# A change to a kernel

A Trainium2 kernel in Tile. Each change is traced through the code before it is run; then its result is given, and at the end why.

## The kernel

This version passes the check below. Parts that the changes do not touch are left out, as marked.

~~~python
from contextlib import ExitStack
import concourse.bass as bass
import concourse.tile as tile
from concourse import mybir
from concourse.masks import make_identity
from concourse._compat import with_exitstack
# ... lines 7 to 12 stand in the diff
LN_EPS = 1e-5
ATT_EPS = 1e-6
# ... lines 15 to 20 stand in the diff
    ctx: ExitStack,
    tc: tile.TileContext,
    x: bass.AP,
    wq: bass.AP,
    bq: bass.AP,
    wk: bass.AP,
    bk: bass.AP,
    wv: bass.AP,
    bv: bass.AP,
    gamma: bass.AP,
    w_gate: bass.AP,
    w_up: bass.AP,
    w_down: bass.AP,
    out: bass.AP,
):
    nc = tc.nc
    B, C, L = x.shape
    FF = w_gate.shape[0]
    P = 128
    T = 2
    GT = T * P
    NG = C // GT
    N = B * NG
    KC = L // P
    NB = FF // 64
    HF = T * FF
    NIC = HF // P
    CB = P // BLK
    NS = NIC + T * L // P
    I32 = mybir.dt.int32
    U16 = mybir.dt.uint16
    ctx.enter_context(tc.manual_schedule())
    const = ctx.enter_context(tc.tile_pool(name="const", bufs=1))
    small = ctx.enter_context(tc.tile_pool(name="small", bufs=3))
# ... lines 55 to 62 stand in the diff
    def group_of(t: bass.AP, n: int) -> bass.AP:
        b, g = divmod(n, NG)
        return t[b, g * GT : (g + 1) * GT, :].rearrange("(p t) d -> p t d", t=T)
# ... lines 66 to 84 stand in the diff
                w[p0 : p0 + 64, 0 : nb * L].rearrange("p (j k) -> p j k", k=L),
                part[rows, :].rearrange("(j p) k -> p j k", p=64),
            )
        wgu_n.append(w)
        load_x(len(wgu_n))
    wqk_n = const.tile([P, 2, KC, L], F32, tag="wqk_n", name="wqk_n")
    nc.sync.dma_start(wqk_n[:, 0], wq.rearrange("(t p) k -> p t k", p=P))
    nc.sync.dma_start(wqk_n[:, 1], wk.rearrange("(t p) k -> p t k", p=P))
    wv_sb = const.tile([P, KC, L + 2], F32, tag="wv", name="wv_sb")
# ... lines 94 to 98 left out
    bqk_col = const.tile([P, 2 * KC], F32, tag="bqk", name="bqk_col")
    nc.sync.dma_start(bqk_col[:, 0:KC], bq.rearrange("(c p) -> p c", p=P))
    nc.sync.dma_start(bqk_col[:, KC:], bk.rearrange("(c p) -> p c", p=P))
    nc.sync.dma_start(wv_sb[:, :, P], bv.rearrange("(c p) -> p c", p=P))
# ... lines 103 to 109 stand in the diff
    load_x(5)
    load_x(6)
    ident = const.tile([P, P], F32, tag="ident", name="ident")
# ... lines 113 to 119 stand in the diff
    nc.scalar.activation(small.tile([P, 1], F32, tag="warm", name="warm"), ident[:, 0:1], AF.Silu)
    def largest(sc: bass.AP, src: bass.AP):
        nc.vector.tensor_reduce(
            sc, src.rearrange("p a (n k) -> p a n k", k=BLK), AX.X, ALU.max, apply_absolute_value=True
        )
    def inverse(sc: bass.AP, nm: str, turned=None) -> bass.AP:
        n = sc.shape[1]
        tag = "invw" if turned is None else "inv"
        inv = small.tile([P, NS * CB], F32, tag=tag, name=f"inv_{nm}", bufs=2)[:, 0:n]
        nc.vector.tensor_scalar(sc, sc, 1.0 / 6.0, MIN_SCALE, ALU.mult, ALU.max)
        if turned is None:
            nc.vector.reciprocal(inv, sc)
# ... lines 132 to 199 stand in the diff
        r = small.tile(shape, F32, tag=f"isq_r{shape}", name=f"isq_r_{nm}")
        nc.vector.tensor_scalar(y.bitcast(I32), v.bitcast(I32), 1, None, ALU.logical_shift_right)
        nc.vector.tensor_scalar(
            y.bitcast(I32), y.bitcast(I32), -1.0, float(0x5F3759DF), ALU.mult, ALU.add
        )
        return y, r
    def inv_sqrt_steps(dst: bass.AP, v: bass.AP, y: bass.AP, r: bass.AP):
        for i in range(3):
            nc.gpsimd.tensor_tensor(r, y, y, ALU.mult)
            nc.gpsimd.tensor_tensor(r, r, v, ALU.mult)
            nc.gpsimd.tensor_scalar(r, r, -0.5, 1.5, ALU.mult, ALU.add)
            nc.gpsimd.tensor_tensor(y if i < 2 else dst, y, r, ALU.mult)
    stats, xnt, xqt, hs, gates = {}, {}, {}, {}, {}
    grams, whole, ready = {}, {}, {}
    def statistics(*ns: int):
        ns = [n for n in ns if n < N]
# ... lines 216 to 218 left out
        mv = small.tile([P, 3 * T, 2], F32, tag="mv", name=f"mv_{ns[0]}")[:, 0:K, :]
        st = small.tile([P, 3 * T, 6], F32, tag="bn", name=f"bn_{ns[0]}", bufs=2)[:, 0:K, :]
        for i, n in enumerate(ns):
# ... lines 222 to 225 left out
        ve = small.tile([P, 3 * T], F32, tag="ve", name=f"ve_{ns[0]}", bufs=2)[:, 0:K]
        nc.vector.tensor_scalar(ve, mv[:, :, 1], LN_EPS, None, ALU.add)
        return ns, mv, ve, inv_sqrt_first(ve, f"ln{ns[0]}")
    def deviations(state):
        if state is None:
            return
        ns, mv, ve, first = state
        K = T * len(ns)
        rstd = small.tile([P, 3 * T], F32, tag="rstd", name=f"rstd_{ns[0]}")[:, 0:K]
        shift = small.tile([P, 3 * T], F32, tag="shift", name=f"shift_{ns[0]}")[:, 0:K]
        nc.gpsimd.tensor_scalar(shift, mv[:, :, 0], -1.0, None, ALU.mult)
        inv_sqrt_steps(rstd, ve, *first)
        nc.gpsimd.tensor_tensor(shift, shift, rstd, ALU.mult)
        for i, n in enumerate(ns):
            part = slice(i * T, (i + 1) * T)
            stats[n] = rstd[:, part], shift[:, part]
    def normalize(n: int):
        if n >= N:
            return
        rstd, shift = stats.pop(n)
        for t in range(T):
            nc.scalar.activation(
# ... lines 248 to 250 left out
                scale=rstd[:, t : t + 1],
                bias=shift[:, t : t + 1],
            )
    def evict(dst: bass.AP, src: bass.AP):
        nc.scalar.copy(dst, src)
    def gram_step(n: int):
        if n >= N:
            return
        b, g = divmod(n, NG)
        if g == 0:
            grams[b] = ps_gr.tile([P, 512], F32, tag="gram", name=f"gram_{b}")
        xn = xns[n % len(xns)]
        for t in range(T):
            for c, o in ((0, 0), (1, L + 1)):
                nc.tensor.matmul(
# ... lines 266 to 269 left out
                    stop=(g == NG - 1 and t == T - 1),
                    skip_group_check=True,
                )
    def turn_xn(n: int):
        if n >= N:
            return
        xn = xns[n % len(xns)]
        tp = ps_tp.tile([P, 512], F32, tag="tp", name=f"tp_xn{n}")
        for c in range(KC):
# ... lines 279 to 300 stand in the diff
        scales[n] = small.tile([P, NS * CB], F32, tag="scs", name=f"scs_{n}", bufs=2)[:, 0 : ng * CB]
        sc = scales[n].rearrange("p (b g) -> p g b", b=CB)
        src = hs.pop(n).rearrange("p (t f) -> p t f", t=T)
        largest(sc[:, 0:NIC, :], src)
# ... lines 305 to 316 stand in the diff
        nc.tensor.transpose(tp[0:n, 0:P], sc, ident)
        st = small.tile([P, P], F32, tag="sct", name=f"sct_{key}", bufs=2)
# ... lines 319 to 325 stand in the diff
            .rearrange("(b g) t -> b (g t)", b=CB)
# ... lines 327 to 371 stand in the diff
            hs[n][:, o : o + nb * 64],
            si[:, :nb, :].rearrange("p j f -> p (j f)"),
# ... lines 374 to 398 stand in the diff
    def open_bank(pool, tag: str):
        od = pool.tile([P, 512], F32, tag=tag, name=f"zero_{tag}")
        nc.tensor.matmul(od, zero[:, 0:P], zero, start=True, stop=True)
        opened[tag] = od
    def keep_busy(count: int):
        for _ in range(count):
            nc.tensor.matmul(opened["at"], zero[:, 0:P], zero, start=True, stop=True)
    def preset(n: int, pool=ps_at, tag: str = "at"):
        m_b = whole[n // NG][1]
        ready[n] = pool.tile([P, T, L], F32, tag=tag, name=f"at_{n}")
        nc.scalar.copy(ready[n], m_b.unsqueeze(1).to_broadcast([P, T, L]))
    def attend(n: int):
        M = whole[n // NG][0]
        xt = xnt.pop(n)
        for t in range(T):
            for c in range(KC):
                nc.tensor.matmul(
                    ready[n][:, t, :],
                    xt[:, c, t * P : (t + 1) * P],
                    M[:, c, :],
                    start=False,
                    stop=(c == KC - 1),
                    skip_group_check=True,
                )
    def gated(n: int, od):
        nc.vector.tensor_tensor(gates[n], gates[n], od, ALU.mult)
    def finish(n: int, adder):
        if n < 0:
            return
        gate = gates.pop(n)
        adder.tensor_tensor(gate, gate, x_last.pop(n), ALU.add)
        to_store.append((n, gate))
    to_store = []
    def store():
        while to_store:
            n, gate = to_store.pop()
            nc.sync.dma_start(group_of(out, n), gate)
    def spread_rows(dst: bass.AP, t: bass.AP, nm: str):
        ps = ps_tp.tile([P, 512], F32, tag="tp", name=f"pb_{nm}")
        for c in range(KC):
            nc.tensor.transpose(
                ps[:, c * P : (c + 1) * P], t[:, c : c + 1].to_broadcast([P, P]), ident
            )
        evict(dst, ps[:, 0:L])
    def attention(b: int):
        gram = grams[b]
        S = alg.tile([P, KC, L + 1], F32, tag="S", name=f"S_{b}")
# ... lines 446 to 466 stand in the diff
                nc.tensor.matmul(
                    ps[:, 0 : L + 1],
                    wqkt[:, k, i * P : (i + 1) * P],
                    S[:, k, :],
                    start=(k == 0),
                    stop=(k == KC - 1),
# ... lines 473 to 480 stand in the diff
            nc.vector.scalar_tensor_tensor(
                prod,
# ... lines 483 to 485 left out
                ALU.mult,
                ALU.mult,
                accum_out=n2[:, i : i + 1],
            )
            nc.vector.tensor_copy(ru[:, i : i + 1], ps[:, L : L + 1])
            if s == 0:
# ... lines 492 to 509 stand in the diff
        yield
        ps = ps_tp.tile([P, KC, L], F32, tag="tp", name=f"pq_{b}")
# ... lines 512 to 517 left out
        evict(R, ps)
        yield
        yield
        r_b = alg.tile([P, L], F32, tag="row", name=f"rb_{b}", bufs=2)
        spread_rows(r_b, r[:, 0:KC], f"r{b}")
        ps = ps_od.tile([P, KC, L], F32, tag="od", name=f"pa_{b}")
        for c in range(KC):
            j = slice(L + c * P, L + (c + 1) * P)
            for k in range(KC):
                nc.tensor.matmul(
# ... lines 528 to 535 stand in the diff
            nc.vector.scalar_tensor_tensor(
                G1[:, c, :], r_b, bqk_col[:, i : i + 1], ps[:, c, :], ALU.mult, ALU.add
            )
# ... lines 539 to 544 stand in the diff
            for k in range(KC):
                nc.tensor.matmul(
                    ps[:, 0 : L + 2],
                    G1[:, k, t * P : (t + 1) * P],
                    wv_sb[:, k, :],
                    start=(k == 0),
# ... lines 551 to 559 stand in the diff
                tg[:, t : t + 1], r[:, t : t + 1], ATT_EPS, ps[:, L + 1 : L + 2], ALU.mult, ALU.add
            )
        nc.vector.reciprocal(tg, tg)
        nc.vector.tensor_scalar(tg, tg, gam, None, ALU.mult)
        MT = alg.tile([P, KC, L + 1], F32, tag="Q", name=f"MT_{b}")
        for t, ps in enumerate(pts):
            d = slice(t * (P + 1), t * (P + 1) + P)
            rest = slice(0, P + 1) if t else slice(P, L + 1)
            nc.vector.scalar_tensor_tensor(
                MT[:, t, d], ps[:, d], tg[:, t : t + 1], ident, ALU.mult, ALU.add
            )
            nc.vector.tensor_scalar(MT[:, t, rest], ps[:, rest], tg[:, t : t + 1], None, ALU.mult)
        yield
        ps = ps_tp.tile([P, KC, L], F32, tag="tp", name=f"pM_{b}")
# ... lines 574 to 577 left out
        M = alg.tile([P, KC, L], F32, tag="M", name=f"M_{b}", bufs=2)
        evict(M, ps)
# ... lines 580 to 589 stand in the diff
            tp = ps_tp.tile([P, 512], F32, tag="tp", name=f"tp_gu{j0}_{c}")
            for j in range(nb):
# ... lines 592 to 598 stand in the diff
        H = P // 2
        ends = small.tile([P, KC, P], F32, tag="ends", name="ends", bufs=1)
        w3 = wdz.rearrange("p (t f) -> p t f", t=KC)
        nc.scalar.copy(ends[:, :, 0:H], w3[:, :, FF - H : FF])
        nc.scalar.copy(ends[:, :, H:P], w3[:, :, 0:H])
        nc.gpsimd.memset(wdt[H:P, half, :], 0.0)
        nc.gpsimd.memset(wdt[0:H, half + 1, :], 0.0)
        for i in range(0, NIC - 1, 2):
            tp = ps_tp.tile([P, 512], F32, tag="tp", name=f"tp_d{i}")
            at = [i + k if i + k < half else i + k + 2 for k in range(2)]
            for k in range(2):
                f0 = at[k] * P if at[k] < half else (at[k] - half - 2) * P + H
                for t in range(KC):
                    nc.tensor.transpose(
                        tp[:, k * L + t * P : k * L + (t + 1) * P], w3[:, t, f0 : f0 + P], ident
                    )
            if at[1] == at[0] + 1:
                evict(wdt[:, at[0] : at[0] + 2, :].rearrange("p i n -> p (i n)"), tp)
            else:
                for k in range(2):
                    evict(wdt[:, at[k], :], tp[:, k * L : (k + 1) * L])
            yield
        tp = ps_tp.tile([P, 512], F32, tag="tp", name="tp_d")
        for t in range(KC):
            nc.tensor.transpose(tp[:, t * P : (t + 1) * P], ends[:, t, :], ident)
        evict(wdt[0:H, half, :], tp[0:H, 0:L])
        evict(wdt[H:P, half + 1, :], tp[H:P, 0:L])
        yield
    wqkt = const.tile([P, KC, 2 * L], F32, tag="wqkt", name="wqkt")
    def turn_qk():
        for c in range(KC):
            tp = ps_tp.tile([P, 512], F32, tag="tp", name=f"tp_qk{c}")
            for s in range(2):
                for t in range(KC):
                    o = s * L + t * P
                    nc.tensor.transpose(
                        tp[:, o : o + P], wqk_n[:, s, t, c * P : (c + 1) * P], ident
                    )
            evict(wqkt[:, c, :], tp)
# ... lines 638 to 655 stand in the diff
    wz = rounded(w0, tw)
    normalize(1)
    xz = rounded(s_x, tx)
    turn_gu(0, wz)
    turn_xq(0, xz)
# ... lines 661 to 670 stand in the diff
    keep_busy(5)
    turn_xq(1, rounded(s_x, tx))
    w2 = scale_gu(2, nc.gpsimd)
# ... lines 674 to 685 stand in the diff
    wz = rounded(w2, tw)
    normalize(3)
# ... lines 688 to 694 stand in the diff
    turn_xn(3)
# ... lines 696 to 824 stand in the diff
            moments = statistics(s + 5, s + 6)
# ... lines 826 to 879 stand in the diff
    'L0_attn_Wq',
    'L0_attn_bq',
# ... lines 882 to 891 left out
def kernel(**inputs):
# ... lines 893 to 899 left out
    for name in _INS:
        a = _np.ascontiguousarray(inputs[name])
        arrays[f"in_{name}_dram"] = a
        args.append(nc.dram_tensor(f"in_{name}_dram", a.shape, _mybir.dt.from_np(a.dtype), kind="ExternalInput").ap())
    for i, (shape, dtype) in enumerate(_OUTS):
        dt = _mybir.dt.from_np(_np.dtype(dtype))
        args.append(nc.dram_tensor(f"out_{i}_dram", shape, dt, kind="ExternalOutput").ap())
# ... lines 907 to 911 left out
~~~

## The check

Each version is built for the chip and then run in the instruction-level simulator with its race detector on. The run must end, and the outputs must be finite and agree with the reference within bounds. A version can fail by a data race, a semaphore race, a deadlock, NaN or inf, wrong values, a read of memory that it has not written, or a refusal by the build. The simulator fills memory that was never written with NaN and refuses most reads of bytes that still belong to an earlier tile. Tile gives a tile its slot at its first write; tiles of one tag take their slots in the order in which the code first writes them, while other ready work may be reordered; a deadlock over slots is found when the kernel is built.

## Change 1, to the kernel above

~~~diff
--- before.py
+++ after.py
@@ -7,6 +7,7 @@
 F32 = mybir.dt.float32
 BF16 = mybir.dt.bfloat16
 F16 = mybir.dt.float16
+F32R = mybir.dt.float32r
 AF = mybir.ActivationFunctionType
 ALU = mybir.AluOpType
 AX = mybir.AxisListType
@@ -15,6 +16,8 @@
 MIN_SCALE = 1e-12
 BLK = 16
 F16_EXPONENT = 0x7C00
+SHORT = 1.0 - 2.0**-13
+STEP = 2.0**12
 DOWN = 1.0 - 3 * 2.0**-24
 @with_exitstack
 def kernel_body(
@@ -55,8 +58,8 @@
     tok = ctx.enter_context(tc.tile_pool(name="tok", bufs=1))
     alg = ctx.enter_context(tc.tile_pool(name="alg", bufs=1))
     ps_tp = ctx.enter_context(tc.tile_pool(name="ps_tp", bufs=2, space=bass.MemoryType.PSUM))
-    ps_gu = ctx.enter_context(tc.tile_pool(name="ps_gu", bufs=2, space=bass.MemoryType.PSUM))
-    ps_od = ctx.enter_context(tc.tile_pool(name="ps_od", bufs=2, space=bass.MemoryType.PSUM))
+    ps_gu = ctx.enter_context(tc.tile_pool(name="ps_gu", bufs=3, space=bass.MemoryType.PSUM))
+    ps_od = ctx.enter_context(tc.tile_pool(name="ps_od", bufs=1, space=bass.MemoryType.PSUM))
     dram = ctx.enter_context(tc.tile_pool(name="dram", bufs=2, space=bass.MemoryType.DRAM))
     ps_at = ctx.enter_context(tc.tile_pool(name="ps_at", bufs=1, space=bass.MemoryType.PSUM))
     ps_gr = ctx.enter_context(tc.tile_pool(name="ps_gr", bufs=1, space=bass.MemoryType.PSUM))
@@ -66,19 +69,20 @@
     x_sb = {}
     def load_x(n: int):
         if n < N:
-            xt = tok.tile([P, T, L], F32, tag="x", name=f"x_{n}", bufs=6)
+            xt = tok.tile([P, T, L], F32, tag="x", name=f"x_{n}", bufs=5)
             nc.sync.dma_start(xt, group_of(x, n))
             x_sb[n] = xt
     x_last = {}
-    def reload_x(n: int):
+    def reload_x(n: int, tag: str = "xl"):
         if 0 <= n < N:
-            x_last[n] = tok.tile([P, T, L], F32, tag="xl", name=f"xl_{n}", bufs=3)
+            x_last[n] = tok.tile([P, T, L], F32, tag=tag, name=f"xl_{n}", bufs=2)
             nc.sync.dma_start(x_last[n], group_of(x, n))
     chunks = [(j0, min(4, NB - j0)) for j0 in range(0, NB, 4)]
     wgu_n = []
     load_x(0)
     for j0, nb in chunks:
-        w = tok.tile([P, HF], F32, tag="h", name=f"wgu_n{j0}", bufs=4)
+        tag, bufs = ("h", 3) if len(wgu_n) < 2 else ("hqt", 1)
+        w = tok.tile([P, HF], F32, tag=tag, name=f"wgu_n{j0}", bufs=bufs)
         rows = slice(j0 * 64, (j0 + nb) * 64)
         for p0, part, queue in ((0, w_gate, nc.sync if j0 else nc.scalar), (64, w_up, nc.sync)):
             queue.dma_start(
@@ -103,7 +107,7 @@
     gam = const.tile([P, 1], F32, tag="gam", name="gam")
     nc.sync.dma_start(gam, gamma.partition_broadcast(P))
     load_x(4)
-    wd_n = tok.tile([P, NS * P], F32, tag="se", name="wd_n", bufs=2)[:, 0:HF]
+    wd_n = tok.tile([P, NS * P], F32, tag="se", name="wd_n", bufs=1)[:, 0:HF]
     nc.sync.dma_start(
         wd_n.rearrange("p (t i) -> p t i", t=KC), w_down.rearrange("(t p) i -> p t i", p=P)
     )
@@ -113,7 +117,7 @@
     make_identity(nc, ident)
     nc.gpsimd.memset(wv_sb[:, :, L + 1 : L + 2], 1.0)
     xns = []
-    for i in range(5):
+    for i in range(4):
         xn = const.tile([P, T, L + 1], F32, tag=f"xn{i}", name=f"xn{i}")
         nc.gpsimd.memset(xn[:, :, L : L + 1], 1.0)
         xns.append(xn)
@@ -132,68 +136,59 @@
         else:
             nc.vector.reciprocal(inv.rearrange("p (g b) -> p g b", b=CB), turned)
         return inv
-    def over(src: bass.AP, inv: bass.AP, F: int, kind: str, nm: str, sc=None):
-        a = src.shape[1]
-        most = T * L if kind == "x" else HF
-        tag, bufs = {"x": ("yx", 2), "h": ("yh", 1), "w": ("hqt", 2)}[kind]
-        y = tok.tile([P, most], F32, tag=tag, name=f"y_{nm}", bufs=bufs)[:, 0:F]
+    def over(y: bass.AP, src: bass.AP, inv: bass.AP):
+        a, n = src.shape[1], inv.shape[1]
         nc.vector.scalar_tensor_tensor(
             y.rearrange("p (a n k) -> p a n k", a=a, k=BLK),
             src.rearrange("p a (n k) -> p a n k", k=BLK),
             DOWN,
-            inv.rearrange("p (a n) -> p a n", a=a).unsqueeze(3).to_broadcast([P, a, F // a // BLK, BLK]),
+            inv.rearrange("p (a n) -> p a n", a=a).unsqueeze(3).to_broadcast([P, a, n // a, BLK]),
             ALU.mult,
             ALU.mult,
         )
-        return sc, y, F, kind, nm
-    def scaled(src: bass.AP, F: int, kind: str, nm: str, multiplier=nc.vector):
-        n, a = F // BLK, src.shape[1]
-        most = T * L if kind == "x" else HF
-        sc = small.tile([P, most // BLK], F32, tag="scx" if kind == "x" else "sch", name=f"sc_{nm}")[:, 0:n]
+    def scaled(src: bass.AP, y: bass.AP, nm: str, multiplier=nc.vector):
+        a = src.shape[1]
+        n = y.shape[1] // BLK
+        sc = small.tile([P, NIC * CB], F32, tag="sch", name=f"sc_{nm}")[:, 0:n]
         largest(sc, src)
         inv = inverse(sc, nm)
         if multiplier is nc.vector:
-            return over(src, inv, F, kind, nm, sc)
-        nc.vector.tensor_scalar(inv, inv, DOWN, None, ALU.mult)
-        y = tok.tile([P, most], F32, tag="hqt", name=f"y_{nm}", bufs=2)[:, 0:F]
-        multiplier.tensor_tensor(
-            y.rearrange("p (a n k) -> p a n k", a=a, k=BLK),
-            src.rearrange("p a (n k) -> p a n k", k=BLK),
-            inv.rearrange("p (a n) -> p a n", a=a).unsqueeze(3).to_broadcast([P, a, n // a, BLK]),
-            ALU.mult,
-        )
-        return sc, y, F, kind, nm
-    def short(state):
-        sc, y, F, kind, nm = state
-        most = T * L if kind == "x" else HF
-        t = tok.tile([P, most], F16, tag="tx" if kind == "x" else "th", name=f"t_{nm}", bufs=2)[:, 0:F]
+            over(y, src, inv)
+        else:
+            nc.vector.tensor_scalar(inv, inv, DOWN, None, ALU.mult)
+            multiplier.tensor_tensor(
+                y.rearrange("p (a n k) -> p a n k", a=a, k=BLK),
+                src.rearrange("p a (n k) -> p a n k", k=BLK),
+                inv.rearrange("p (a n) -> p a n", a=a).unsqueeze(3).to_broadcast([P, a, n // a, BLK]),
+                ALU.mult,
+            )
+        return sc, y, nm
+    def short(y: bass.AP, nm: str):
+        return short_part(grid_tile(y, nm), y, 0, y.shape[1])
+    def grid_tile(y: bass.AP, nm: str):
+        return tok.tile([P, NS * P], F16, tag="t", name=f"t_{nm}", bufs=2)[:, 0 : y.shape[1]]
+    def short_part(t: bass.AP, y: bass.AP, lo: int, hi: int):
         upper = y.bitcast(BF16).rearrange("p (f two) -> p f two", two=2)[:, :, 1]
-        nc.scalar.activation(t, upper, AF.Copy, scale=1.0 + 2.0**-9)
+        nc.scalar.activation(t[:, lo:hi], upper[:, lo:hi], AF.Copy, scale=1.0 + 2.0**-9)
         return t
-    def on_grid(state, t):
-        sc, y, F, kind, nm = state
-        most = T * L if kind == "x" else HF
-        m = tok.tile([P, most], BF16, tag="mx" if kind == "x" else "mh", name=f"m_{nm}")[:, 0:F]
+    def on_grid(t: bass.AP, nm: str):
+        m = tok.tile([P, NS * P], BF16, tag="m", name=f"m_{nm}")[:, 0 : t.shape[1]]
         nc.vector.tensor_scalar(m.bitcast(U16), t.bitcast(U16), F16_EXPONENT, None, ALU.bitwise_and)
         nc.vector.tensor_scalar(m, m.bitcast(F16), 1.0, 96.0, ALU.max, ALU.mult)
         q = t.bitcast(BF16)
         nc.vector.tensor_tensor(q, m, t, ALU.add)
         nc.vector.tensor_tensor(q, q, m, ALU.subtract)
         return q
-    def rounded(state, t, multiplier=nc.vector) -> bass.AP:
-        return rescaled(state, on_grid(state, t), multiplier)
-    def rescaled(state, q, multiplier=nc.vector) -> bass.AP:
-        sc, y, F, kind, nm = state
-        multiplier.tensor_tensor(
+    def rounded(state, t) -> bass.AP:
+        sc, y, nm = state
+        q = on_grid(t, nm)
+        nc.vector.tensor_tensor(
             y.rearrange("p (n k) -> p n k", k=BLK),
             q.rearrange("p (n k) -> p n k", k=BLK),
-            sc.unsqueeze(2).to_broadcast([P, F // BLK, BLK]),
+            sc.unsqueeze(2).to_broadcast([P, sc.shape[1], BLK]),
             ALU.mult,
         )
         return y
-    def inv_sqrt(dst: bass.AP, v: bass.AP, nm: str):
-        first = inv_sqrt_first(v, nm)
-        inv_sqrt_steps(dst, v, *first)
     def inv_sqrt_first(v: bass.AP, nm: str):
         shape = list(v.shape)
         y = small.tile(shape, F32, tag=f"isq_y{shape}", name=f"isq_y_{nm}")
@@ -279,22 +274,21 @@
             for t in range(T):
                 o = c * GT + t * P
                 nc.tensor.transpose(tp[:, o : o + P], xn[:, t, c * P : (c + 1) * P], ident)
-        xt = tok.tile([P, KC, GT], F32, tag="xnt", name=f"xnt_{n}", bufs=11)
+        xt = tok.tile([P, KC, GT], F32, tag="xnt", name=f"xnt_{n}", bufs=10)
         evict(xt.rearrange("p c t -> p (c t)"), tp)
         xnt[n] = xt
     def tokens(n: int) -> bass.AP:
         return xns[n % len(xns)][:, :, 0:L]
     def scale_x(n: int):
-        return scaled(tokens(n), T * L, "x", f"x{n}")
-    def xqt_tile(n: int):
-        tag, bufs = ("gate", 7) if n < 4 else ("xqt", 2)
-        xqt[n] = tok.tile([P, T, KC, P], F32, tag=tag, name=f"xqt_{n}", bufs=bufs)
-        return xqt[n].rearrange("p t c k -> p (t c k)")
+        y = tok.tile([P, T * L], F32, tag="f", name=f"y_x{n}", bufs=2)
+        return scaled(tokens(n), y, f"x{n}")
+    HELD = 4
     def turn_xq(n: int, xq: bass.AP):
         tp = ps_tp.tile([P, 512], F32, tag="tp", name=f"tp_xq{n}")
         for o in range(0, T * L, P):
             nc.tensor.transpose(tp[:, o : o + P], xq[:, o : o + P], ident)
-        evict(xqt_tile(n), tp)
+        xqt[n] = tok.tile([P, T, KC, P], F32, tag=f"xq{n % 3}", name=f"xqt_{n}", bufs=2)
+        evict(xqt[n].rearrange("p t c k -> p (t c k)"), tp)
     scales, spread_sc, turned = {}, {}, {}
     def scale_h(n: int, m: int = N):
         ng = NS if m < N else NIC
@@ -305,12 +299,12 @@
         if m < N:
             largest(sc[:, NIC:, :], tokens(m))
         inv = inverse(scales[n], f"h{n}", sc)
-        inv_x[n] = inv[:, NIC * CB :]
-        return over(src, inv[:, 0 : NIC * CB], HF, "h", f"h{n}")
-    inv_x = {}
-    def scale_x_of(n: int, h: int):
-        return over(tokens(n), inv_x.pop(h), T * L, "x", f"x{n}")
-    def turn_scales(key):
+        y = tok.tile([P, NS * P], F32, tag="y", name=f"y_h{n}", bufs=1)[:, 0 : ng * P]
+        over(y[:, 0:HF], src, inv[:, 0 : NIC * CB])
+        if m < N:
+            over(y[:, HF:], tokens(m), inv[:, NIC * CB :])
+        return y
+    def turn_scales(key, tag: str = "se"):
         sc = scales.pop(key)
         n = sc.shape[1]
         tp = ps_tp.tile([P, 512], F32, tag="tp", name=f"tp_sc{key}")
@@ -319,7 +313,8 @@
         evict(st[0:n, :], tp[0:n, 0:P])
         there = dram.tile([NS * CB, P], F32, tag="there", name=f"there_{key}")
         nc.sync.dma_start(there[0:n, :], st[0:n, :])
-        se = tok.tile([P, NS * P], F32, tag="se", name=f"se_{key}", bufs=2)[:, 0 : n * BLK]
+        most = NS * P if tag == "se" else HF
+        se = tok.tile([P, most], F32, tag=tag, name=f"se_{key}", bufs=1 if tag == "se" else 3)[:, 0 : n * BLK]
         nc.sync.dma_start(
             se,
             there[0:n, :]
@@ -327,45 +322,75 @@
             .unsqueeze(1)
             .to_broadcast([CB, BLK, n * BLK]),
         )
-        se = se.rearrange("p (g t) -> p g t", t=P)
         spread_sc[key] = se
-    def turn_q(kind: str, n: int, q: bass.AP):
+    def turn_q(n: int, q: bass.AP, tag: str = "qt"):
         F = q.shape[1]
-        qt = tok.tile([P, F // P, P], BF16, tag=f"qt{kind}", name=f"qt_{kind}{n}", bufs=2 if kind == "h" else 1)
-        nc.sync.dma_start_transpose(qt, q)
-        turned[kind, n] = qt
+        most = NS if tag == "qt" else NIC
+        qt = tok.tile([P, most, P], BF16, tag=tag, name=f"qt_{n}", bufs=1 if tag == "qt" else 3)
+        nc.sync.dma_start_transpose(qt[:, 0 : F // P, :], q)
+        turned[n] = qt.rearrange("p g t -> p (g t)")
     def rescale_x(n: int, key: int):
-        nc.vector.tensor_tensor(
-            xqt_tile(n),
-            turned.pop(("x", n)).rearrange("p g t -> p (g t)"),
-            spread_sc[key][:, NIC:, :].rearrange("p g t -> p (g t)"),
-            ALU.mult,
-        )
-    def rescale_h(n: int):
-        ht = tok.tile([P, HF], F32, tag="hqt", name=f"hqt_{n}", bufs=2)
-        hqt[n] = ht.rearrange("p (g t) -> p g t", t=P)
-        nc.vector.tensor_tensor(
-            ht,
-            turned.pop(("h", n)).rearrange("p g t -> p (g t)"),
-            spread_sc[n][:, 0:NIC, :].rearrange("p g t -> p (g t)"),
-            ALU.mult,
-        )
-    def gate_up(n: int, t: int, j0: int, nb: int):
+        f = tok.tile([P, T * L], F32, tag="f", name=f"f_{n}", bufs=2)
+        nc.gpsimd.tensor_tensor(f, turned[key][:, HF:], spread_sc[key][:, HF:], ALU.mult)
+        return f
+    def part(n: int, i: int):
+        return tok.tile([P, T * L], F32R, tag=f"xq{i}", name=f"xq{i}_{n}", bufs=2)
+    def part_a(n: int, f: bass.AP):
+        a = part(n, 0)
+        nc.scalar.activation(a, f, AF.Copy, scale=SHORT)
+        xqt[n] = [a]
+    def part_b(n: int, f: bass.AP):
+        b = part(n, 1)
+        nc.gpsimd.tensor_tensor(b, f, xqt[n][0].bitcast(F32), ALU.subtract)
+        xqt[n].append(b)
+    def part_m(n: int):
+        a, b = xqt[n]
+        m = part(n, 2)
+        nc.vector.scalar_tensor_tensor(m, b.bitcast(F32), -STEP, a.bitcast(F32), ALU.mult, ALU.add)
+        xqt[n] = [z.rearrange("p (t c k) -> p t c k", t=T, c=KC) for z in (a, b, m)]
+    def rescale_h(n: int, lo: int = 0, hi: int = HF):
+        if lo == 0:
+            ht = tok.tile([P, HF], F32, tag="hqt", name=f"hqt_{n}", bufs=1)
+            hqt[n] = ht.rearrange("p (g t) -> p g t", t=P)
+        ht = hqt[n].rearrange("p g t -> p (g t)")
+        nc.vector.tensor_tensor(ht[:, lo:hi], turned[n][:, lo:hi], spread_sc[n][:, lo:hi], ALU.mult)
+        if hi == HF:
+            turned.pop(n), spread_sc.pop(n)
+    def gu_begin(n: int, t: int, i: int):
+        j0, nb = chunks[i]
         if n not in hs:
-            hs[n] = tok.tile([P, HF], F32, tag="h", name=f"h_{n}", bufs=4)
-        gu = ps_gu.tile([P, 512], F32, tag="gu", name=f"gu_{n}_{t}_{j0}")
-        for c in range(KC):
+            hs[n] = tok.tile([P, HF], F32, tag="h", name=f"h_{n}", bufs=3)
+        gu = ps_gu.tile([P, 512], F32, tag="gu", name=f"gu_{n}_{t}_{i}")
+        if n <= HELD:
+            pairs = [(xqt[n][:, t, c, :], wp[i, c][:, 0 : nb * P]) for c in range(KC)]
+        else:
+            cols = slice(j0 * P, (j0 + nb) * P)
+            pairs = [(xqt[n][k][:, t, c, :], wgu[k][:, c, cols]) for k in range(2) for c in range(KC)]
+        for k, (x_k, w_k) in enumerate(pairs):
             nc.tensor.matmul(
-                gu[:, : nb * P],
-                xqt[n][:, t, c, :],
-                wgu[:, c, j0 * P : (j0 + nb) * P],
-                start=(c == 0),
-                stop=(c == KC - 1),
-            )
+                gu[:, : nb * P], x_k, w_k, start=(k == 0), stop=(k == len(pairs) - 1), skip_group_check=True
+            )
+        if n > HELD:
+            nc.scalar.activation(gu[:, : nb * P], gu[:, : nb * P], AF.Copy, scale=1.0 + 1.0 / STEP)
+        return n, t, i, gu
+    def gu_end(state):
+        n, t, i, gu = state
+        j0, nb = chunks[i]
+        if n > HELD:
+            cols = slice(j0 * P, (j0 + nb) * P)
+            for c in range(KC):
+                nc.tensor.matmul(
+                    gu[:, : nb * P],
+                    xqt[n][2][:, t, c, :],
+                    wgu[2][:, c, cols],
+                    start=False,
+                    stop=(c == KC - 1),
+                    skip_group_check=True,
+                )
         pair = gu[:, : nb * P].rearrange("p (j s f) -> p j s f", s=2, f=64)
-        si = tok.tile([P, 4, 64], F32, tag="si", name=f"si_{n}_{t}_{j0}", bufs=3)
+        si = tok.tile([P, 4, 64], F32, tag="si", name=f"si_{n}_{t}_{i}", bufs=3)
         nc.scalar.activation(si[:, :nb, :], pair[:, :, 0, :], AF.Silu)
-        up = tok.tile([P, 4, 64], F32, tag="up", name=f"up_{n}_{t}_{j0}", bufs=3)
+        up = tok.tile([P, 4, 64], F32, tag="up", name=f"up_{n}_{t}_{i}", bufs=3)
         nc.scalar.copy(up[:, :nb, :], pair[:, :, 1, :])
         o = t * FF + j0 * 64
         nc.gpsimd.tensor_tensor(
@@ -374,25 +399,27 @@
             up[:, :nb, :].rearrange("p j f -> p (j f)"),
             ALU.mult,
         )
-    hqt = {}
-    def down(n: int):
-        od = ps_od.tile([P, T, L], F32, tag="od", name=f"dn_{n}")
+    def gate_up(n: int, t: int, i: int):
+        gu_end(gu_begin(n, t, i))
+    hqt, ods = {}, {}
+    def down(n: int, part: int, parts: int = 2, banks=None):
         half = NIC // T
-        for t in range(T):
-            for i in range(half + 1):
-                nc.tensor.matmul(
-                    od[:, t, :],
-                    hqt[n][:, t * half + i, :],
-                    wdt[:, t * (half + 1) + i, :],
-                    start=(i == 0),
-                    stop=(i == half),
-                )
+        t, i = divmod(part, parts)
+        if n not in ods:
+            ods[n] = ps_od.tile([P, T, L], F32, tag="od", name=f"dn_{n}")
+        size = (half + 1) // parts
+        for i in range(i * size, (i + 1) * size):
+            nc.tensor.matmul(
+                ods[n][:, t, :],
+                hqt[n][:, t * half + i, :],
+                wdt[:, t * (half + 1) + i, :],
+                start=(i == 0),
+                stop=(i == half),
+            )
+    def gate_of(n: int):
+        gates[n] = tok.tile([P, T, L], F32, tag="gate", name=f"gate_{n}", bufs=6)
+        nc.scalar.activation(gates[n], ods.pop(n), AF.Silu)
         hqt.pop(n)
-        return od
-    def gate_of(n: int, od):
-        gate = tok.tile([P, T, L], F32, tag="gate", name=f"gate_{n}", bufs=7)
-        nc.scalar.activation(gate, od, AF.Silu)
-        gates[n] = gate
     zero = alg.tile([P, 512], BF16, tag="zero", name="zero")
     nc.gpsimd.memset(zero, 0.0)
     opened = {}
@@ -446,21 +473,19 @@
         evict(S[:, 0, :], gram[:, 0 : L + 1])
         evict(S[:, 1, P : L + 1], gram[:, L + 1 : L + 2 + P])
         yield
-        yield
-        yield
         ps = ps_tp.tile([P, 512], F32, tag="tp", name=f"pS_{b}")
         nc.tensor.transpose(ps[:, 0:P], S[:, 0, P:L], ident)
         evict(S[:, 1, 0:P], ps[:, 0:P])
         u_b = alg.tile([P, L], F32, tag="row", name=f"ub_{b}", bufs=2)
         spread_rows(u_b, S[:, :, L], f"u{b}")
+        yield
         n2 = small.tile([P, 2 * KC], F32, tag="n2", name=f"n2_{b}", bufs=1)
         ru = small.tile([P, 2 * KC], F32, tag="ru", name=f"ru_{b}", bufs=1)
         Q = alg.tile([P, KC, L], F32, tag="Q", name=f"Q_{b}")
         yield
-        yield
         xs = []
         for i, (pool, tag) in enumerate(
-            ((ps_od, "od"), (ps_tp, "tp"), (ps_tp, "tp"), (ps_od, "od"))
+            ((ps_tp, "tp"), (ps_tp, "tp"), (ps_gu, "gu"), (ps_od, "od"))
         ):
             ps = pool.tile([P, 512], F32, tag=tag, name=f"px_{b}_{i}")
             for k in range(KC):
@@ -473,8 +498,6 @@
                 )
             xs.append(ps)
         yield
-        yield
-        yield
         for i, ps in enumerate(xs):
             s, t = divmod(i, KC)
             prod = alg.tile([P, L], F32, tag="prod", name=f"prod_{b}_{i}")
@@ -492,18 +515,17 @@
                 nc.vector.scalar_tensor_tensor(
                     Q[:, t, :], u_b, bqk_col[:, i : i + 1], ps[:, 0:L], ALU.mult, ALU.add
                 )
-        yield
         r = small.tile([P, 2 * KC], F32, tag="r", name=f"r_{b}", bufs=1)
         nc.vector.tensor_tensor(r, ru, nb_col, ALU.add)
         nc.vector.tensor_tensor(ru, ru, r, ALU.add)
         nc.vector.tensor_tensor(ru, ru, bqk_col, ALU.mult)
         nc.vector.tensor_tensor(n2, n2, ru, ALU.add)
         inv = small.tile([P, 2 * KC], F32, tag="invn", name=f"inv_{b}", bufs=1)
-        inv_sqrt(inv, n2, f"n{b}")
+        first = inv_sqrt_first(n2, f"n{b}")
+        yield
+        yield
+        inv_sqrt_steps(inv, n2, *first)
         nc.gpsimd.tensor_tensor(r, r, inv, ALU.mult)
-        yield
-        yield
-        yield
         yield
         for t in range(KC):
             nc.vector.tensor_scalar(Q[:, t, :], Q[:, t, :], inv[:, t : t + 1], None, ALU.mult)
@@ -528,8 +550,6 @@
                     ps[:, c, :], wqkt[:, k, j], R[:, k, :], start=(k == 0), stop=(k == KC - 1)
                 )
         yield
-        yield
-        yield
         G1 = alg.tile([P, KC, L], F32, tag="G1", name=f"G1_{b}")
         for c in range(KC):
             i = KC + c
@@ -539,6 +559,7 @@
             nc.vector.tensor_scalar(
                 G1[:, c, :], G1[:, c, :], inv[:, i : i + 1], 1.0, ALU.mult, ALU.add
             )
+        yield
         pts = []
         for t in range(KC):
             ps = ps_tp.tile([P, 512], F32, tag="tp", name=f"pm_{b}_{t}")
@@ -551,9 +572,6 @@
                     stop=(k == KC - 1),
                 )
             pts.append(ps)
-        yield
-        yield
-        yield
         tg = small.tile([P, KC], F32, tag="tg", name=f"tg_{b}", bufs=1)
         for t, ps in enumerate(pts):
             nc.vector.scalar_tensor_tensor(
@@ -580,10 +598,11 @@
         m_b = alg.tile([P, L], F32, tag="mrow", name=f"mb_{b}", bufs=2)
         spread_rows(m_b, MT[:, :, P], f"m{b}")
         whole[b] = M, m_b
-    wgu = const.tile([P, KC, NB * P], F32, tag="wgu", name="wgu")
+    wgu = [const.tile([P, KC, NB * P], F32R, tag=f"wgu{i}", name=f"wgu{i}") for i in range(3)]
+    wp = {}
     def scale_gu(i: int, multiplier):
-        nb = chunks[i][1]
-        return scaled(wgu_n[i][:, 0 : nb * L].unsqueeze(1), nb * L, "w", f"gu{i}", multiplier)
+        y = wgu_n[i][:, 0 : chunks[i][1] * L]
+        return scaled(y.unsqueeze(1), y, f"gu{i}", multiplier)
     def turn_gu(i: int, wz):
         j0, nb = chunks[i]
         for c in range(KC):
@@ -592,7 +611,28 @@
                 nc.tensor.transpose(
                     tp[:, j * P : (j + 1) * P], wz[:, j * L + c * P : j * L + (c + 1) * P], ident
                 )
-            evict(wgu[:, c, j0 * P : (j0 + nb) * P], tp[:, : nb * P])
+            wp[i, c] = tok.tile([P, 512], F32, tag="gate", name=f"wp_{i}_{c}", bufs=6)
+            evict(wp[i, c][:, : nb * P], tp[:, : nb * P])
+    def split_gu(i: int, tag: str = "y"):
+        j0, nb = chunks[i]
+        cols = slice(j0 * P, (j0 + nb) * P)
+        if tag == "y":
+            rest = tok.tile([P, NS * P], F32, tag=tag, name=f"rest_{i}", bufs=1)
+            rest = [rest[:, c * 512 : c * 512 + nb * P] for c in range(KC)]
+        else:
+            rest = [tok.tile([P, T * L], F32, tag=tag, name=f"rest_{i}_{c}", bufs=6)[:, 0 : nb * P] for c in range(KC)]
+        c_, d_, m_ = ([w[:, c, cols] for c in range(KC)] for w in wgu)
+        for c in range(KC):
+            nc.scalar.activation(c_[c], wp[i, c][:, 0 : nb * P], AF.Copy, scale=SHORT)
+            nc.gpsimd.tensor_tensor(rest[c], wp[i, c][:, 0 : nb * P], c_[c].bitcast(F32), ALU.subtract)
+        yield
+        for c in range(KC):
+            nc.scalar.activation(d_[c], rest[c], AF.Copy, scale=STEP)
+            nc.gpsimd.tensor_tensor(rest[c], d_[c].bitcast(F32), c_[c].bitcast(F32), ALU.subtract)
+        yield
+        for c in range(KC):
+            nc.scalar.activation(m_[c], rest[c], AF.Copy, scale=1.0 / STEP)
+        yield
     wdt = const.tile([P, NIC + 1, L], F32, tag="wdt", name="wdt")
     def turn_d(wdz):
         half = NIC // T
@@ -638,18 +678,20 @@
     nb_col = const.tile([P, 2 * KC], F32, tag="nb", name="nb_col")
     def spread_biases():
         nc.gpsimd.tensor_scalar(nb_col, bqk_col, float(C), None, ALU.mult)
+    def short_of(state):
+        return short(state[1], state[2])
     def pieces(n: int, i: int):
         for t in range(T):
-            gate_up(n, t, *chunks[i])
+            gate_up(n, t, i)
     open_bank(ps_at, "at")
     deviations(statistics(0))
     w0 = scale_gu(0, nc.vector)
     normalize(0)
-    tw = short(w0)
+    tw = short_of(w0)
     moments = statistics(1)
     s_x = scale_x(0)
     deviations(moments)
-    tx = short(s_x)
+    tx = short_of(s_x)
     gram_step(0)
     turn_xn(0)
     keep_busy(9)
@@ -661,10 +703,10 @@
     w1 = scale_gu(1, nc.gpsimd)
     s_x = scale_x(1)
     moments = statistics(2)
-    gate_up(0, 0, *chunks[0])
-    tx = short(s_x)
-    tw = short(w1)
-    gate_up(0, 1, *chunks[0])
+    gate_up(0, 0, 0)
+    tx = short_of(s_x)
+    tw = short_of(w1)
+    gate_up(0, 1, 0)
     deviations(moments)
     gram_step(1)
     turn_xn(1)
@@ -674,12 +716,12 @@
     pieces(1, 0)
     wz = rounded(w1, tw)
     normalize(2)
-    tw = short(w2)
+    tw = short_of(w2)
     turn_gu(1, wz)
     moments = statistics(3)
     s_x = scale_x(2)
     deviations(moments)
-    tx = short(s_x)
+    tx = short_of(s_x)
     gram_step(2)
     turn_xn(2)
     pieces(0, 1)
@@ -688,7 +730,7 @@
     pieces(1, 1)
     turn_xq(2, rounded(s_x, tx))
     s_x = scale_x(3)
-    tx = short(s_x)
+    tx = short_of(s_x)
     moments = statistics(4, 5, 6)
     pieces(2, 0)
     gram_step(3)
@@ -696,129 +738,132 @@
     xz = rounded(s_x, tx)
     deviations(moments)
     turn_gu(2, wz)
-    wd = scaled(wd_n.unsqueeze(1), HF, "w", "d")
+    wd = scaled(wd_n.unsqueeze(1), wd_n, "d")
     pieces(2, 1)
     normalize(4)
     pieces(0, 2)
-    td = short(wd)
+    td = short_of(wd)
     turn_xq(3, xz)
     s_x = scale_x(4)
-    tx = short(s_x)
+    tx = short_of(s_x)
+    parts = split_gu(0)
+    next(parts)
     pieces(1, 2)
+    next(parts)
     wdz = rounded(wd, td)
     turn_qk()
     wd_turns = turn_d(wdz)
+    next(parts)
+    parts = split_gu(1)
+    next(parts)
     pieces(2, 2)
+    next(parts)
     load_x(7)
     load_x(8)
-    h_state = scale_h(0)
+    next(parts)
+    y_h = scale_h(0)
     normalize(5)
-    gate_up(3, 0, *chunks[0])
+    gate_up(3, 0, 0)
     next(wd_turns)
-    gate_up(3, 1, *chunks[0])
-    th = short(h_state)
+    next(wd_turns)
+    gate_up(3, 1, 0)
+    th = short(y_h, "h0")
+    next(wd_turns)
     next(wd_turns)
     gram_step(4)
     turn_xn(4)
+    for _ in wd_turns:
+        pass
     turn_scales(0)
     turn_xq(4, rounded(s_x, tx))
-    turn_q("h", 0, on_grid(h_state, th))
-    gate_up(3, 0, *chunks[1])
-    next(wd_turns)
-    gate_up(3, 1, *chunks[1])
-    next(wd_turns)
-    h_state = 1, scale_h(1, 5)
-    th = short(h_state[1])
+    turn_q(0, on_grid(th, "h0"))
+    gate_up(3, 0, 1)
+    gate_up(3, 1, 1)
+    y_h = scale_h(1, 5)
+    th = short(y_h, "h1")
     spread_biases()
-    gate_up(3, 0, *chunks[2])
-    next(wd_turns)
-    gate_up(3, 1, *chunks[2])
-    next(wd_turns)
+    gate_up(3, 0, 2)
+    gate_up(3, 1, 2)
     gram_step(5)
-    s_x = scale_x_of(5, 1)
-    tx = short(s_x)
     turn_xn(5)
     turn_scales(1)
-    turn_q("h", 1, on_grid(h_state[1], th))
-    turn_q("x", 5, on_grid(s_x, tx))
+    rescale_h(0)
+    turn_q(1, on_grid(th, "h1"))
     load_x(9)
-    rescale_h(0)
     normalize(6)
     moments = statistics(7, 8)
     att = None
     def turn():
         if att:
             next(att, None)
-    def close(f: int, adder):
-        if f in ready:
-            gated(f, ready.pop(f))
-            finish(f, adder)
+    def close(f: int):
+        gated(f, ready.pop(f))
+        finish(f, nc.gpsimd)
     for s in range(3, N - 1):
         load_x(s + 7)
-        reload_x(s - 7)
+        reload_x(s - 6)
+        f = s - 7
         more_x = s + 3 < N
-        now = [s - 1] if s < N - 3 else [s - 1, s] if s == N - 3 else [s]
-        before = [s - 2] if s < N - 2 else [s - 2, s - 1]
-        work = []
-        def take(h: int):
-            work.append((h, scale_h(h, s + 3)))
-        pieces(s + 1, 0)
+        pairs = [(s + 1, t, i) for i in range(len(chunks)) for t in range(T)]
+        turn()
+        u0 = gu_begin(*pairs[0])
+        if f >= 0:
+            preset(f)
+        xs = rescale_x(s + 2, s - 2) if 4 < s + 2 < N else None
         gram_step(s + 3)
-        pieces(s + 1, 1)
         if more_x and (s + 3) % NG == NG - 1:
             att = attention((s + 3) // NG)
         turn()
-        take(now[0])
+        y_h = scale_h(s - 1, s + 3)
+        th = grid_tile(y_h, f"h{s - 1}")
+        u1 = gu_begin(*pairs[1])
+        gu_end(u0)
+        if xs is not None:
+            part_a(s + 2, xs)
         if s == 3:
-            pieces(s + 1, 2)
-            for _ in wd_turns:
-                pass
-        if s < N - 2:
-            ths = [short(h_state) for h, h_state in work]
-        if s > 3:
-            pieces(s + 1, 2)
+            parts = split_gu(2, "gate")
+            next(parts)
         if s % 2:
             deviations(moments)
+        u2 = gu_begin(*pairs[2])
+        gu_end(u1)
+        if xs is not None:
+            part_b(s + 2, xs)
+        if s == 3:
+            next(parts)
+            for q in range(2 * T):
+                down(0, q)
+            gate_of(0)
+        if f >= 0:
+            attend(f)
+        turn_xn(s + 3)
+        short_part(th, y_h, 0, FF)
+        u3 = gu_begin(*pairs[3])
+        gu_end(u2)
+        short_part(th, y_h, FF, HF)
         turn()
-        close(s - 8, nc.gpsimd)
-        for h in now[1:]:
-            take(h)
-            ths.append(short(work[-1][1]))
+        rescale_h(s - 2)
         if more_x:
-            s_x = scale_x_of(s + 3, now[0])
-            tx = short(s_x)
-        if 4 < s + 2 < N:
-            rescale_x(s + 2, s - 2)
-        if s == N - 3:
-            rescale_h(before.pop())
-        if s % NG < NG - 1:
-            turn_xn(s + 3)
+            short_part(th, y_h, HF, NS * P)
+        if xs is not None:
+            part_m(s + 2)
+        if f >= 0:
+            close(f)
+        u4 = gu_begin(*pairs[4])
+        gu_end(u3)
+        turn_scales(s - 1)
+        down(s - 2, 0)
+        u5 = gu_begin(*pairs[5])
+        gu_end(u4)
+        down(s - 2, 1)
+        turn_q(s - 1, on_grid(th, f"h{s - 1}"))
         turn()
-        if s >= 7:
-            preset(s - 7)
-        od = down(s - 3)
-        for h in now:
-            turn_scales(h)
-        if s % NG == NG - 1:
-            turn_xn(s + 3)
-        turn()
-        gate_of(s - 3, od)
-        if s >= 7:
-            attend(s - 7)
-        turn()
-        if s == N - 2:
-            ths = [short(h_state) for h, h_state in work]
-            turn()
-            rescale_h(before[0])
-        for (h, h_state), th in zip(work, ths):
-            turn_q("h", h, on_grid(h_state, th))
-        if s < N - 2:
-            turn()
-        if more_x:
-            turn_q("x", s + 3, on_grid(s_x, tx))
-        if s < N - 2:
-            for h in before:
-                rescale_h(h)
+        gu_end(u5)
+        if s == 3:
+            next(parts)
+        down(s - 2, 2)
+        down(s - 2, 3)
+        gate_of(s - 2)
         store()
         normalize(s + 4)
         if s % 2 == 0:
@@ -826,54 +871,62 @@
         turn()
     n = N - 1
     f = n - 7
-    turn()
-    turn()
-    od = down(n - 3)
-    while next(att, att) is not att:
+    for _ in att:
         pass
-    gate_of(n - 3, od)
-    rescale_h(n - 2)
-    close(f - 1, nc.gpsimd)
-    h_state = scale_h(n)
-    store()
-    banks = (ps_at, "at"), (ps_gr, "gram"), (ps_gu, "gu"), (ps_gu, "gu")
+    y_h = scale_h(n - 1)
+    th = short(y_h, f"h{n - 1}")
+    turn_scales(n - 1, "h")
+    banks = (ps_at, "at"), (ps_gr, "gram"), (ps_gu, "gu"), (ps_gu, "gu"), (ps_gu, "gu")
     for bank in banks[1:]:
         open_bank(*bank)
-    reload_x(f)
     reload_x(f + 1)
-    for i in range(f + 2, N):
+    reload_x(f + 2, "f")
+    for i in range(f + 3, N):
         x_last[i] = x_sb[i]
-    for i in range(3):
+    for i in range(5):
         preset(f + i, *banks[i])
-    th = short(h_state)
-    preset(f + 3, *banks[3])
-    od = down(n - 2)
+    for i in range(5):
+        attend(f + i)
+    close(f)
+    close(f + 1)
+    store()
+    turn_q(n - 1, on_grid(th, f"h{n - 1}"), "h")
+    rescale_h(n - 2)
+    y_h = scale_h(n)
+    th = short(y_h, f"h{n}")
+    preset(f + 5, *banks[0])
     turn_scales(n)
-    gate_of(n - 2, od)
-    turn_q("h", n, on_grid(h_state, th))
+    for q in range(2 * T):
+        down(n - 2, q)
+    gate_of(n - 2)
+    close(f + 2)
+    store()
+    turn_q(n, on_grid(th, f"h{n}"))
+    close(f + 3)
+    close(f + 4)
+    store()
     rescale_h(n - 1)
-    for i in range(4):
-        attend(f + i)
-        close(f + i, nc.gpsimd)
-        store()
-        preset(f + i + 4, *banks[i])
-    od = down(n - 1)
-    rescale_h(n)
-    gate_of(n - 1, od)
-    for i in (4, 5):
-        attend(f + i)
-        close(f + i, nc.gpsimd)
+    preset(f + 6, *banks[1])
+    preset(f + 7, *banks[2])
+    attend(f + 5)
+    for q in range(2 * T):
+        down(n - 1, q)
+    gate_of(n - 1)
+    close(f + 5)
     store()
-    od = down(n)
-    gate_of(n, od)
-    attend(n - 1)
-    close(n - 1, nc.gpsimd)
+    attend(f + 6)
+    attend(f + 7)
+    rescale_h(n, 0, (NIC // T + 1) * P)
+    rescale_h(n, (NIC // T + 1) * P)
+    close(f + 6)
     store()
-    attend(n)
-    at, gate, x_n = ready.pop(n), gates.pop(n), x_last.pop(n)
+    gate = tok.tile([P, T, L], F32, tag="gate", name=f"gate_{n}", bufs=6)
     for t in range(T):
-        nc.vector.tensor_tensor(gate[:, t, :], gate[:, t, :], at[:, t, :], ALU.mult)
-        nc.vector.tensor_tensor(gate[:, t, :], gate[:, t, :], x_n[:, t, :], ALU.add)
+        for q in range(2):
+            down(n, t * 2 + q)
+        nc.scalar.activation(gate[:, t, :], ods[n][:, t, :], AF.Silu)
+        nc.vector.tensor_tensor(gate[:, t, :], gate[:, t, :], ready[n][:, t, :], ALU.mult)
+        nc.vector.tensor_tensor(gate[:, t, :], gate[:, t, :], x_last[n][:, t, :], ALU.add)
         nc.sync.dma_start(group_of(out, n)[:, t, :], gate[:, t, :])
 _INS = [
     'L0_attn_x',
~~~

### Trace

1. The diff, hunk by hunk.
- Constants `F32R`, `SHORT`, `STEP` are added.
- PSUM pools change: `ps_gu` 2 to 3, `ps_od` 2 to 1.
- SBUF slots change: `x` 6 to 5, `xl` 3 to 2, `h` 4 to 3, `hqt` 2 to 1, `se` 2 to 1, `gate` 7 to 6, `xnt` 11 to 10, `xns` 5 to 4.
- The scaling helpers share tags `f`, `y`, `t`, `m`, `sch`.
- `xqt` moves to tags `xq0..2`. New are `part_a/b/m`, `split_gu`, and a `wgu` of three F32R tiles.
- `gate_up` splits into `gu_begin` and `gu_end`; `down` comes in quarters.
- `attention` loses yields and puts one `px` tile in `gu`.
- Main loop and tail are reordered; `se` and `qt` of group n-1 go to tag `h`.

2. Sizes. L=256 gives KC=2. Three chunks and the 64-row `ends` of `turn_d` fit NB=11, so FF=704, HF=1408, NIC=11, NS=15, `half`=5. In `down`, `size = (half + 1) // parts` is 3, so parts 0 and 1 cover i=0..5, with start at 0 and stop at 5. B and C are not printed; N=32 and NG=8 fit `f = n - 7` and `preset`, and are used below.

3. PSUM space: 2+3+1+1+1 = 8 banks, exactly the eight of 2 KiB.

4. Does the split give the right product? With x=a+b and w=c+d/S, `gu_begin` forms (ac+bd)(1+1/S). `part_m` gives a-Sb, and `split_gu` gives (d-c)/S. Their product is ad/S - ac/S - bd + bc. The sum is ac+bc+ad/S+bd/S = (a+b)(c+d/S). The third product has the size of 2^-12 of the result, so its rounding is small. The algebra is right.

5. Is the ACT rewrite of `gu` before `start=False` safe? The Trainium skill's PSUM page says that ACT writes leave the written-bits alone and that a later matmul without start adds where they are set. The first matmul covered exactly `gu[:, : nb * P]`, also for nb=3, so the bits are set on every column used.

6. Can `gu` run out? Order: u0, u1, end u0, u2, end u1, u3 and so on. At most two tiles are open, with three slots.

7. Does attention find its bank? Five `turn()` calls stand in each trip. `attention(0)` starts at s=4, whose turns run sections 1 to 4; s=5 runs 5 to 9; s=6 runs 10 to 14. The body has 13 yields, so it ends with section 14, before `preset(0)` at s=7. Section 4 fills two `tp`, one `gu` and one `od` at the last turn of s=4, after `gate_of`. Section 5 reads them at the first turn of s=5, with no tile written between. Section 11 writes `pa` in `od` at the second turn of s=6, and section 12 reads it at the third, before `down(s - 2, 0)`. The fourth turn, with `od` open, runs sections 3, 8 and 13, which touch only `tp`. For s=12 to 14, 20 to 22 and 28 to 30 the same numbers hold.

8. `se` with one slot. `turn_scales(0)` comes after `for _ in wd_turns`, so `wd_n` is dead. `turn_scales(1)` precedes `rescale_h(0)` in the code, so the SP load of `se_1` waits for a later DVE instruction. That one needs `se_0` and `qt_0`, issued earlier on SP, and `hqt`, last read by `turn_gu(2)`. No cycle. The old code has the same kind of wait: `load_x(6)`, with six slots, before `normalize(0)`.

9. `gate` with six slots. Six `wp` tiles fill it. At s=3 `rest_2_0` and `rest_2_1` follow u1, the last reader of chunk 0, and take those slots. Then `gate_of(0)` needs a chunk 1 slot, whose last reader is u3, later in the code. Does u3 need ACT work behind `gate_0`? PE has `turn_xn(6)` between, needing a `tp` slot whose evictions are earlier, and u3 takes u0's bank, ended earlier. So PE reaches u3 and frees the slot; slow, but acyclic. Later, live gates are s-6..s-3, the unstored f, and the new one: six.

10. `xq` tags. `xqt_0..4` take xq0, xq1, xq2, xq0, xq1. At s=3 parts a and b of group 5 take the slots of `xqt_0` and `xqt_1`; m takes the second slot of xq2. At s=4 group 6 replaces `xqt_3` and `xqt_4`, both finished. A middle trip replaces group s while s+1 is read.

11. `split_gu(2)` runs its third section before s=3 ends; the first user of `wgu` is n=5 at s=4. For the `y` tag, `rest_0` ends before `rest_1` starts, and `rest_1` before `y_h0`.

12. Keys. At s=3 `rescale_x(5, 1)` reads `turned[1][:, HF:]`, filled by `scale_h(1, 5)`, and stands before the pop in `rescale_h(1)`. At s=13 `rescale_x(15, 11)` uses the scales of s=12. At s=29 and 30 `scale_h` returns HF columns, covered by the two `short_part` calls.

13. Rings. `xnt`: at s=7 tiles 0..9 are live, and `attend(0)` precedes `turn_xn(10)`. `xns`: `normalize(s + 4)` overwrites group s, last used in trip s-3. `xl`: s-6 is loaded while s-7 is used. `h`: h_(s+1) needs h_(s-2), read in trip s-1. `t`: `th0` takes `td`'s slot while `tx4` lives. `hqt`: `down(0)` at s=3 precedes `rescale_h(1)`. `sch` never holds more than three.

14. Tail, n=31, f=24. `x_last` 24 and 25 use `xl`, 26 uses `f`, 27..31 are the five `x` tiles. `se_14` takes the slot of h_13 and `qt_14` that of h_14, both already scaled. `open_bank` sets the bits of gram and of three `gu` tiles before the presets. `preset(29)` follows `close(24)`; 30 and 31 follow the closes of 25 and 26. `rescale_h(29)` precedes `turn_scales(31)` and `turn_q(31)`. `down(31)` reads `hqt` written by both halves.

15. SBUF in bytes. Changes: x -2048, xl -2048, h -5632, se -7680, y +2048, hqt -5632, t and m 0, gate -2048, xq +8192, xnt -2048, qt -2816, wgu +22528, xn -2056, `scx` -384: growth about 376. A full sum of printed tiles, with a separate 2048 for `R`, gives about 213,400 against about 208 KiB. The same sum puts the passing version near 213,040, also over, so at least one assumed tile is wrong. `R`'s tag stands in left-out lines. If it shares a slot, the new total is about 211,400. The sum stays open, with a risk of refusal.

16. Operands. GpSimd touches only SBUF in `part_b` and `split_gu`; each F32R product has both operands F32R; `part_m` reads SBUF through F32 bitcasts. In `over`, DVE in place on `wgu_n` is elementwise at equal positions.

17. Weighing. No certain fault appears. The riskiest new access is `gate_of(0)` taking a `wp` slot; it is closed by `u3 = gu_begin(*pairs[3])`, which PE reaches without the ACT work behind `gate_0`. What remains is the tight SBUF total and slot waits at build. The forecast is a pass.

Verdict before the run: it passes the check (chance of passing: 74 in 100).

### Result

The version passed the check.

## Why change 1 passed

A near version deadlocked:

~~~text
DeadlockException: Deadlock detected!
Tile y_h0_745 (needed by I-746, InstTensorScalarPtr from kernel.py::141) is waiting for a slot of tag 'y' of pool 'tok' (bufs=1); all of that tag's slots are held by rest_1_735.
Tile h_3_749 (needed by I-757, InstTensorTensor from kernel.py::396) is waiting for a slot of tag 'h' of pool 'tok' (bufs=3); all of that tag's slots are held by h_0_306, h_1_379, h_2_550.
Tile tp_xn4_802 (needed by I-803, InstMatmult from kernel.py::276) is waiting for a slot of tag 'tp' of pool 'ps_tp' (bufs=2); all of that tag's slots are held by tp_d4_785, tp_d6_792.
[cut]
~~~

From that version to this one:

~~~diff
--- before.py
+++ after.py
@@ -621,5 +621,5 @@
             rest = [rest[:, c * 512 : c * 512 + nb * P] for c in range(KC)]
         else:
-            rest = [tok.tile([P, T * L], F32, tag=tag, name=f"rest_{i}_{c}", bufs=2)[:, 0 : nb * P] for c in range(KC)]
+            rest = [tok.tile([P, T * L], F32, tag=tag, name=f"rest_{i}_{c}", bufs=6)[:, 0 : nb * P] for c in range(KC)]
         c_, d_, m_ = ([w[:, c, cols] for c in range(KC)] for w in wgu)
         for c in range(KC):
@@ -754,9 +754,11 @@
     turn_qk()
     wd_turns = turn_d(wdz)
+    next(parts)
+    parts = split_gu(1)
+    next(parts)
     pieces(2, 2)
     next(parts)
     load_x(7)
     load_x(8)
-    parts = split_gu(1)
     next(parts)
     y_h = scale_h(0)
@@ -771,5 +773,4 @@
     gram_step(4)
     turn_xn(4)
-    next(parts)
     for _ in wd_turns:
         pass
@@ -783,5 +784,4 @@
     spread_biases()
     gate_up(3, 0, 2)
-    next(parts)
     gate_up(3, 1, 2)
     gram_step(5)
@@ -811,7 +811,4 @@
             preset(f)
         xs = rescale_x(s + 2, s - 2) if 4 < s + 2 < N else None
-        if s == 3:
-            parts = split_gu(2, "f")
-            next(parts)
         gram_step(s + 3)
         if more_x and (s + 3) % NG == NG - 1:
@@ -824,4 +821,7 @@
         if xs is not None:
             part_a(s + 2, xs)
+        if s == 3:
+            parts = split_gu(2, "gate")
+            next(parts)
         if s % 2:
             deviations(moments)
~~~

The riskiest spot is the single slot of tag `y`, shared by `rest_0`, `rest_1` and then every `y_h`. It holds because all three sections of `split_gu(1)` stand before `y_h = scale_h(0)`: a `next(parts)` right after `parts = split_gu(1)`, one after `pieces(2, 2)`, one after `load_x(8)`. The last reader of `rest_1`, the ACT copy scaled by `1.0 / STEP`, is therefore traced before the first write of `y_h0`.

In the near version only the first section came before `scale_h(0)`. The other two came after `turn_xn(4)` and between the two `gate_up(3, ..., 2)` calls. The message names this pair: `y_h0_745` waits while `rest_1_735` holds `y`. Likely closing of the cycle: with `manual_schedule`, ACT's `short(y_h, "h0")` needs `y_h0` and stands ahead of the later `rest_1` work on ACT.

The other two waits likely follow. `h_0` is read by the blocked `scale_h(0)`, and the evictions of `tp_d4` and `tp_d6` queue on ACT. The deciding rule, from the stated check and the message, is that a slot is taken at first write and freed only after the old tile's last access. `rest_2` on tag `gate` is a separate change that the message does not name.

On a chip. No chip run of this version is shown, and a pass in the simulator leaves that open.

The trace in hindsight. Step 11 decided it: "`rest_0` ends before `rest_1` starts, and `rest_1` before `y_h0`", which recounting the three `next(parts)` calls confirms, though the step gave it one clause and did not count them. Step 17 ranked the `gate_of(0)` slot wait as riskiest. Its argument in step 9 stands, but the near run points to `y`. The changes listed in step 15 do add up to 376 bytes. Its total of about 213,400 bytes rested on left-out lines and an assumed separate `R`; the pass settles that the build finds room. Step 2's N=32 and NG=8 are a guess, since B and C are not printed; the ring and tail checks rest on it.

To carry over. When a staged helper holds a tile in a tag with one slot, and another tile of that tag is written next, count, where work waiting on the second tile would precede stages reading the first on the same engine under `manual_schedule`, that those stages are issued before the second tile's first write.
